# A change to a kernel

A Trainium2 kernel in raw Bass. Each change is traced through the code before it is run; then its result is given, and at the end why.

## The inputs

The reference program's inputs, by name, type and shape:

~~~text
x: float32 [16, 128, 128]
ctx_1024: float32 [16, 128, 128]
L0_xattn_igate_w: float32 [8, 384]
L0_xattn_igate_b: float32 [8]
L0_xattn_fgate_w: float32 [8, 384]
L0_xattn_fgate_b: float32 [8]
L0_xattn_ln_scale: float32 [128]
L0_ffn_k0: bool [256, 512]
L0_ffn_k1: bool [512, 512]
L0_ffn_k2: bool [512, 128]
L0_ffn_s0: float32 []
L0_ffn_s1: float32 []
L0_ffn_s2: float32 []
~~~

## The kernel

This version passes the check below. Parts that the changes do not touch are left out, as marked.

~~~python
from contextlib import ExitStack
import concourse.bass as bass
# ... lines 3 to 8 stand in the diff
B, S, D = 16, 128, 128
NH = 8
DH = D // NH
GB = 4
NG = B // GB
FG = 2
NF = B // FG
FFN_LAG = 5
SLOTS = B + FFN_LAG + 2
# ... lines 18 to 23 stand in the diff
ONE = DH
TOK = FG * S
XR = 3 * GB
# ... lines 27 to 43 stand in the diff
    return tuple([(i, m) for i, m in part if 0 <= i < NF] for part in (early, late))
SUMS = [at for n in range(SLOTS) for part in ffn_of_slot(n) for at in part]
HIDDEN_SUMS = [at for at in SUMS if at[1] < LAST]
def sums_to(f, m):
    return SUMS.index((f, m)) + 1
def hidden_to(f, m):
    return HIDDEN_SUMS.index((f, m)) + 1
def xattn_ffn(nc, x, ctx_in, igate_w, igate_b, fgate_w, fgate_b, ln_scale, k0, k1, k2, s0, s1, s2, running_max, out):
    with ExitStack() as stack:
        def sb(name, shape, dt=F32):
            return stack.enter_context(nc.sbuf_tensor(name, shape, dt))
        def ps(name, shape, dt=F32):
            return stack.enter_context(nc.psum_tensor(name, shape, dt))
        def sem(name):
            return stack.enter_context(nc.semaphore(name))
        ident = sb("ident", [128, 128])
        ident16 = sb("ident16", [128, 128], F16)
        gate_rows = sb("gate_rows", [2 * NH, 3 * D])
        wq = sb("wq", [128, 2, VW])
        wkv = sb("wkv", [128, 2, VW])
# ... lines 64 to 70 stand in the diff
        k0_in = sb("k0_in", [128, 2, F], U8)
        k1_in = sb("k1_in", [128, FT, F], U8)
        k2_in = sb("k2_in", [128, FT, D], U8)
        w0_half = sb("w0_half", [128, 2, F], F16)
        w0 = sb("w0", [128, F], F16)
        w1 = sb("w1", [128, FT, F], F16)
        w2 = sb("w2", [128, FT, D], F16)
        xs = sb("xs", [128, B, D])
        cs_in = sb("cs_in", [128, B, D])
        vals = sb("vals", [128, 2, GB, NH, VW])
        xn = sb("xn", [128, 2 * GB, D])
        st_q = sb("st_q", [128, GB, 6])
        mv_q = sb("mv_q", [128, GB, 2])
        ve_q = sb("ve_q", [128, GB])
        rs_q = sb("rs_q", [128, GB])
        qcT = sb("qcT", [128, 2, GB, 2, S])
        q_heads = sb("q_heads", [128, 2, GB, NH // 2, S])
        f_min = sb("f_min", [128, S])
        f_abs = sb("f_abs", [128, S])
        f_exp = sb("f_exp", [128, S])
# ... lines 91 to 97 stand in the diff
        maxb = sb("maxb", [128, 2, GB, NH, S])
        dmat = sb("dmat", [128, 2, NH, S])
        cmat = sb("cmat", [128, 2, NH, S])
        oT = sb("oT", [128, 2, 2, S])
        den = sb("den", [128, 2, NH])
        hatt = sb("hatt", [128, 2, D])
        st_h = sb("st_h", [128, 2, 6])
# ... lines 105 to 113 left out
        x2 = sb("x2", [128, 2, D])
        x2p = sb("x2p", [128, 2, 2, D], F16)
        x2T = sb("x2T", [128, 2, 2, TOK], F16)
        h1 = sb("h1", [128, FT, 2, TOK], F16)
        h2 = sb("h2", [128, FT, 2, TOK], F16)
        outb = sb("outb", [128, 2, FG, D])
# ... lines 120 to 126 stand in the diff
        gatew_loaded = sem("gatew_loaded")
        ffnw_loaded = sem("ffnw_loaded")
        ffns_loaded = sem("ffns_loaded")
        lns_loaded = sem("lns_loaded")
        ident_ready = sem("ident_ready")
        consts_ready = sem("consts_ready")
        q_heads_cleared = [sem(f"q_heads_cleared{p}") for p in range(2)]
# ... lines 134 to 138 left out
        w1_ready = sem("w1_ready")
        q_stats = sem("q_stats")
        q_rstd = sem("q_rstd")
        xn_ready = sem("xn_ready")
        vals_ready = sem("vals_ready")
        turned = sem("turned")
        turned_out = sem("turned_out")
        gates_ready = sem("gates_ready")
# ... lines 147 to 165 stand in the diff
        o_turned = sem("o_turned")
        o_read = sem("o_read")
        h_stats = sem("h_stats")
        h_centre = sem("h_centre")
        h_rstd = sem("h_rstd")
        x_stats = sem("x_stats")
# ... lines 172 to 177 left out
        x2T_ready = sem("x2T_ready")
# ... lines 179 to 181 left out
        out_ready = sem("out_ready")
        out_stored = [sem(f"out_stored{p}") for p in range(2)]
        dve_own = sem("dve_own")
        act_own = sem("act_own")
        pool_own = sem("pool_own")
        def group_rows(dram, g):
# ... lines 188 to 200 stand in the diff
                         outb[:, f % 2]).then_inc(out_stored[f % 2], 16)
        block = stack.enter_context(nc.Block())
        @block.sync
        def _(sp):
            def load_x(g):
                sp.dma_start(xs[:, GB * g:GB * (g + 1)], group_rows(x, g)).then_inc(x_loaded[g], 16)
            def load_ctx(g):
                sp.dma_start(cs_in[:, GB * g:GB * (g + 1)], group_rows(ctx_in, g)).then_inc(ctx_loaded[g], 16)
            load_x(0)
            for n, bias in enumerate((igate_b, fgate_b)):
                sp.dma_start(bias_in[:, n:n + 1], bias.rearrange("(h a) -> h a", a=1)).then_inc(gatew_loaded, 16)
            load_x(1)
            load_ctx(1)
            for k_dram, k_in in ((k0, k0_in), (k1, k1_in), (k2, k2_in)):
                sp.dma_start(k_in[:, :, :], k_dram.rearrange("(c p) n -> p c n", p=128)).then_inc(ffnw_loaded, 16)
            load_x(2)
            load_x(3)
            def spread_heads(g):
                sp.wait_ge(q_heads_cleared[g % 2], 1)
# ... lines 220 to 243 stand in the diff
                sp.wait_ge(out_stored[p], 16 * (NF // 2))
        @block.tensor
        def _(pe):
# ... lines 247 to 259 stand in the diff
                    pe.wait_ge(gatew_ready, 1)
                pe.wait_ge(turned_out, 2 * (g + 1))
                for n in range(2):
                    for part, w in enumerate((wq, wkv)):
                        for j in range(GB):
# ... lines 265 to 284 stand in the diff
                    if n >= 1:
                        pe.wait_ge(c_ready, 2 * (n - 1) + half + 1)
                    rows = slice(64 * half, 64 * (half + 1))
                    pe.matmul(pS[:, 4 * half:4 * half + 4].rearrange("p h s -> p (h s)"), qcT[rows, g % 2, j, 1],
                              q_heads[rows, g % 2, j].rearrange("p h s -> p (h s)"),
                              start=True, stop=True).then_inc(scores_ready, 1)
            def weigh(n):
                pe.wait_ge(vals_ready, n + 1)
                if n >= 1:
                    pe.wait_ge(o_read, n)
                for half in range(2):
                    pe.wait_ge(c_ready, 2 * n + half + 1)
                    for i in range(4):
                        h = 4 * half + i
                        last = pe.matmul(pO[32 * i:32 * i + VW, half], vals[:, n // GB % 2, n % GB, h],
                                         cmat[:, n % 2, h], start=True, stop=True)
                last.then_inc(pv_ready, 1)
            def turn_o(n):
                pe.wait_ge(oT_ready, n + 1)
                for half in range(2):
                    last = pe.transpose(pO[:, 2 + half], oT[:, n % 2, half], ident[:, :])
                last.then_inc(o_turned, 1)
            def turn_x2(n):
                f, j = divmod(n, FG)
                if j == 0 and f >= 2:
                    pe.wait_ge(x2T_ready, f - 1)
# ... lines 311 to 317 stand in the diff
                if at >= FB:
                    f_before, m_before = SUMS[at - FB]
                    if m_before == LAST:
                        pe.wait_ge(out_ready, f_before + 1)
                    else:
                        pe.wait_ge(ffn_low, hidden_to(f_before, m_before))
                bank = ffn_place(f, m)
                if m == LAST:
                    for j in range(FG):
                        for k in range(FT):
                            if j == 0 and k % FU == 0:
                                pe.wait_ge(ffn_low, hidden_to(f, LAST // 2 + k // FU))
                            for part in range(2):
                                last = pe.matmul(bank[:, 0, D * j:D * (j + 1)], h2[:, k, part, S * j:S * (j + 1)],
                                                 w2[:, k], start=(k == 0 and part == 0),
                                                 stop=(k == FT - 1 and part == 1))
                    last.then_inc(ffn_sums, 1)
                    return
                for u in range(FU):
                    tile = (FU * m + u) % FT
                    columns = slice(128 * tile, 128 * (tile + 1))
                    if m < LAST // 2:
                        if m == 0:
                            pe.wait_ge(w02_ready, 1)
                            pe.wait_ge(x2T_ready, f + 1)
                        for part in range(2):
# ... lines 344 to 350 stand in the diff
                            for part in range(2):
                                last = pe.matmul(bank[:, u], w1[:, k, columns], h1[:, k, part],
                                                 start=(k == 0 and part == 0), stop=(k == FT - 1 and part == 1))
                last.then_inc(ffn_sums, 1)
            def keep_busy(products):
                for _ in range(products):
                    pe.matmul(pF[FB - 1][:, 0, 0:128], ident[:, :], ident[:, :], start=True, stop=True)
            pe.wait_ge(ident_ready, 1)
            keep_busy(8)
            pe.wait_ge(consts_ready, 1)
            pe.wait_ge(gatew_loaded, 16 * 4)
            for part in range(3):
                last = pe.transpose(pF[0][0:D, 0, 2 * NH * part:2 * NH * (part + 1)], gate_rows[:, D * part:D * (part + 1)],
                                    ident[0:2 * NH, 0:2 * NH])
            for j in range(GB):
                last = pe.matmul(pF[0][32 * j:32 * j + VW, 0, 6 * NH:6 * NH + 2], ident[0:NH, 0:VW], bias_in[:, :], start=True, stop=True)
            last.then_inc(gatew_turned, 1)
            turn(0, 1)
            keep_busy(2)
# ... lines 370 to 385 stand in the diff
                early, late = ffn_of_slot(n)
                if prepare and k == 0 and n > 0:
# ... lines 388 to 399 stand in the diff
                    turn(g + 2, 0)
                for f, m in early:
                    ffn(f, m)
                if 0 <= n - 1 < B:
                    turn_o(n - 1)
                for f, m in late:
                    ffn(f, m)
        @block.scalar
        def _(act):
            own = [0]
            def step(ins):
                own[0] += 1
                ins.then_inc(act_own, 1)
                act.wait_ge(act_own, own[0])
            def turn_out(g, part):
# ... lines 415 to 438 stand in the diff
                act.activation(em_row(g), em_row(g), ACT.Copy, bias=EPS).then_inc(am_ready, 1)
            def decay(n, heads):
# ... lines 441 to 456 stand in the diff
            def take_o(n):
                act.wait_ge(pv_ready, n + 1)
                if n >= 2:
                    act.wait_ge(o_turned, n - 1)
                act.copy(oT[:, n % 2], pO[:, 0:2]).then_inc(oT_ready, 1)
            def x2_take_high(n):
# ... lines 463 to 465 left out
                act.copy(x2p[:, n % 2, 0], x2[:, n % 2]).then_inc(x2_high, 1)
# ... lines 467 to 472 left out
            act.dma_start(cs_in[:, 0:GB], group_rows(ctx_in, 0)).then_inc(ctx_loaded[0], 16)
            act.dma_start(gate_rows[0:NH, :], igate_w).then_inc(gatew_loaded, 16)
            act.dma_start(gate_rows[NH:2 * NH, :], fgate_w).then_inc(gatew_loaded, 16)
            act.dma_start(lns[:, :], ln_scale.rearrange("(a d) -> a d", a=1).broadcast_to([128, D])).then_inc(lns_loaded, 16)
            for i, s in enumerate((s0, s1, s2)):
                act.dma_start(s_in[:, i:i + 1], s.rearrange("(a d) -> a d", a=1).broadcast_to([128, 1])).then_inc(ffns_loaded, 16)
# ... lines 479 to 492 stand in the diff
                for f, m in ffn_of_slot(n - 1)[1]:
                    high(f, m)
# ... lines 495 to 520 stand in the diff
            def mark(ins):
                own[0] += 1
                ins.then_inc(dve_own, 1)
                return own[0]
            def step(ins):
                dve.wait_ge(dve_own, mark(ins))
            def q_statistics(n):
                if n >= B:
# ... lines 529 to 532 left out
            def q_moments(n, stats):
                if n >= B:
# ... lines 535 to 539 left out
            def norm_q(n):
                if n >= B:
# ... lines 542 to 546 left out
                dve.tensor_scalar(xn[:, n % (2 * GB)], xs[:, n], mv_q[:, n % GB, 0:1], rs_q[:, n % GB:n % GB + 1],
                                  ALU.subtract, ALU.mult).then_inc(xn_ready, 1)
            def forget_min(g):
                dve.wait_ge(gates_ready, g + 1)
                dve.tensor_scalar(f_min[:, :], pG[:, 1], gate_b[:, 1:2], 0.0, ALU.add, ALU.min).then_inc(f_min_ready, 1)
            def gate_scans(g):
                dve.wait_ge(f_ln_ready, g + 1)
# ... lines 554 to 574 stand in the diff
                    dve.wait_ge(pv_ready, n - 1)
                for half in range(2):
                    part = slice(4 * half, 4 * half + 4)
                    dve.wait_ge(scores_ready, 2 * n + half + 1)
                    dve.scalar_tensor_tensor(out=cmat[:, n % 2, part].rearrange("p h s -> p (h s)"),
                                             in0=pS[:, part].rearrange("p h s -> p (h s)"), scalar=QK_SCALE,
                                             in1=dmat[:, n % 2, part].rearrange("p h s -> p (h s)"),
                                             op0=ALU.mult, op1=ALU.mult).then_inc(c_ready, 1)
            def by_head(n):
                return pO[:, 2:4].rearrange("p a (i v) -> p (a i) v", v=VW)
            def normalizer_1(n):
                dve.wait_ge(o_turned, n + 1)
                dve.wait_ge(am_ready, n // GB + 1)
                return mark(dve.scalar_tensor_tensor(out=den[:, n % 2], in0=by_head(n)[:, :, ONE], scalar=EPS,
                                                     in1=em[:, n // GB % 2, n % GB, 0:NH],
                                                     op0=ALU.subtract, op1=ALU.max, reverse0=True))
            def normalizer_2(n, before):
                dve.wait_ge(dve_own, before)
                return mark(dve.scalar_tensor_tensor(out=den[:, n % 2], in0=by_head(n)[:, :, ONE], scalar=EPS,
                                                     in1=den[:, n % 2], op0=ALU.add, op1=ALU.max))
# ... lines 595 to 597 left out
            def head_out(n, before):
                dve.wait_ge(dve_own, before)
                dve.tensor_tensor(hatt[:, n % 2].rearrange("p (h d) -> p h d", d=DH), by_head(n)[:, :, 0:DH],
                                  den[:, n % 2].unsqueeze(2).broadcast_to([128, NH, DH]), ALU.mult).then_inc(o_read, 1)
# ... lines 602 to 607 left out
            def h_centred(n):
# ... lines 609 to 611 left out
                dve.scalar_tensor_tensor(out=hsc[:, n % 2], in0=hatt[:, n % 2], scalar=mv_h[:, n % 2, 0:1],
                                         in1=lns[:, :], op0=ALU.subtract, op1=ALU.mult).then_inc(h_centre, 1)
            def residual(n):
                if not 0 <= n < B:
# ... lines 616 to 620 left out
                dve.scalar_tensor_tensor(out=x1[:, n % XR], in0=hsc[:, n % 2], scalar=rs_h[:, n % 2:n % 2 + 1],
                                         in1=xs[:, n], op0=ALU.mult, op1=ALU.add).then_inc(x1_ready, 1)
# ... lines 623 to 628 left out
            def norm_x(n):
                if not 0 <= n < B:
# ... lines 631 to 633 left out
                dve.wait_ge(x_stats, n + 1)
                if n >= 2:
                    dve.wait_ge(x2_low, n - 1)
                dve.tensor_scalar(x2[:, e], x1[:, n % XR], mv_x[:, e, 0:1], rs_x[:, e:e + 1],
                                  ALU.subtract, ALU.mult).then_inc(x2_ready, 1)
            def take_x2T(f):
# ... lines 640 to 646 stand in the diff
                    if f >= 2:
                        dve.wait_ge(out_stored[f % 2], 16 * (f // 2))
                    dve.scalar_tensor_tensor(out=outb[:, f % 2].rearrange("p j d -> p (j d)"), in0=ffn_place(f, m)[:, 0],
                                             scalar=s_work[:, 7:8],
                                             in1=x1[:, FG * f % XR:FG * f % XR + FG].rearrange("p j d -> p (j d)"),
                                             op0=ALU.mult, op1=ALU.add).then_inc(out_ready, 1)
                    return
                dve.wait_ge(ffn_high, hidden_to(f, m))
                dve.scalar_tensor_tensor(out=hidden(f, m, 1), in0=ffn_place(f, m), scalar=0.0, in1=hidden(f, m, 0),
                                         op0=ALU.max, op1=ALU.subtract).then_inc(ffn_low, 1)
            def gate_cols(part):
                return pF[0][0:D, 0, 2 * NH * part:2 * NH * (part + 1)].rearrange("p (n h) -> p n h", n=2)
            dve.memset(q_heads[:, 0], 0.0).then_inc(q_heads_cleared[0], 1)
            step(dve.memset(wq[:, :, :], 0.0))
# ... lines 661 to 673 left out
            dve.wait_ge(gatew_turned, 1)
            step(dve.tensor_copy(gate_b[:, :], pF[0][:, 0, 6 * NH:6 * NH + 2]))
            step(dve.tensor_copy(wq[:, :, 0:NH], gate_cols(0)))
            step(dve.tensor_copy(wkv[:, :, 0:NH], gate_cols(1)))
            dve.tensor_tensor(wkv[:, :, 0:NH], gate_cols(2), wkv[:, :, 0:NH], ALU.add).then_inc(gatew_ready, 1)
            q_group(1)
# ... lines 680 to 690 stand in the diff
                before = ffn_of_slot(n - 1)[1]
                early, late = ffn_of_slot(n)
                behind = 0 <= n - 1 < B
                for f, m in before:
                    low(f, m)
                if prepare and k == 0 and n > 0:
                    forget_min(g + 1)
# ... lines 698 to 706 stand in the diff
                    take_x2T((n - FFN_LAG) // FG)
                q_at = q_statistics(n + 3 * GB)
                if behind:
                    at = normalizer_1(n - 1)
                if n >= 1:
                    norm_q(n + 3 * GB - 1)
# ... lines 713 to 720 left out
                if 0 <= n - 2 < B:
# ... lines 722 to 725 left out
                if 0 <= n - 2 < B:
# ... lines 727 to 734 left out
        def _(pool):
            own = [0]
            def step(ins):
                own[0] += 1
                ins.then_inc(pool_own, 1)
                pool.wait_ge(pool_own, own[0])
            def rstd(dst, var, work, scale):
                step(pool.tensor_scalar(work, var, LN_EPS, scale, ALU.add, ALU.mult))
                return pool.tensor_tensor(dst, work, minus_half[:, :], ALU.pow)
            def q_scale(n, count=1):
                if n >= B:
# ... lines 746 to 750 left out
                step(pool.tensor_scalar(ve_q[:, e:e + count], mv_q[:, e:e + count, 1], LN_EPS, None, ALU.add))
                pool.tensor_tensor(rs_q[:, e:e + count], ve_q[:, e:e + count],
                                   minus_half[:, :].broadcast_to([128, count]), ALU.pow).then_inc(q_rstd, count)
            def take_values(n):
                if n >= B:
                    return
                g, j = divmod(n, GB)
                if j == 0:
                    pool.wait_ge(ctx_loaded[g], 16)
# ... lines 760 to 774 stand in the diff
                if n >= 2:
                    pool.wait_ge(x1_ready, n - 1)
                rstd(rs_h[:, e:e + 1], mv_h[:, e, 1:2], ve_h[:, e:e + 1], 1.0).then_inc(h_rstd, 1)
            def x_scale(n):
                e = n % 2
                pool.wait_ge(x_stats, n + 1)
# ... lines 781 to 783 left out
            def x2_take_low(n):
                pool.wait_ge(x2_high, n + 1)
                pool.tensor_tensor(x2p[:, n % 2, 1], x2[:, n % 2], x2p[:, n % 2, 0], ALU.subtract).then_inc(x2_low, 1)
            def ffn_scalars():
                pool.wait_ge(ffns_loaded, 16 * 3)
                step(pool.tensor_scalar(s_work[:, 0:2], s_in[:, 0:2], 0.0, 2.0, ALU.is_ge, ALU.mult))
                step(pool.tensor_scalar(s_work[:, 0:2], s_work[:, 0:2], 1.0, None, ALU.subtract))
                step(pool.tensor_tensor(s_work[:, 2:4], s_work[:, 0:2], s_in[:, 0:2], ALU.mult))
                step(pool.tensor_scalar(s_work[:, 4:5], s_work[:, 0:1], W0_SCALE, None, ALU.mult))
                step(pool.tensor_scalar(s_work[:, 5:6], s_work[:, 1:2], 2.0 * W1_SCALE, None, ALU.mult))
                step(pool.tensor_scalar(s_work[:, 6:7], s_work[:, 1:2], -W1_SCALE, None, ALU.mult))
                step(pool.tensor_tensor(s_work[:, 7:8], s_work[:, 2:3], s_work[:, 3:4], ALU.mult))
                step(pool.tensor_tensor(s_work[:, 7:8], s_work[:, 7:8], s_in[:, 2:3], ALU.mult))
                pool.tensor_scalar(s_work[:, 7:8], s_work[:, 7:8], OUT_SCALE, None, ALU.mult).then_inc(ffns_ready, 1)
            def ffn_weights_0_2():
                pool.wait_ge(ffns_ready, 1)
                pool.wait_ge(ffnw_loaded, 16 * 3)
                for c in range(2):
                    step(pool.tensor_scalar(w0_half[:, c], k0_in[:, c], s_work[:, 4:5], None, ALU.mult))
                step(pool.tensor_tensor(w0[:, :], w0_half[:, 0], w0_half[:, 1], ALU.subtract))
                pool.tensor_scalar(w2[:, :, :], k2_in[:, :, :], 2.0, 1.0, ALU.mult, ALU.subtract).then_inc(w02_ready, 1)
            step(pool.memset(minus_half[:, :], -0.5))
            step(pool.memset(ident[:, :], 0.0))
            pool.affine_select(out=ident[:, :], in_=ident[:, :], compare_op=ALU.not_equal, fill=1.0, base=0,
# ... lines 808 to 816 stand in the diff
            pool.memset(q_heads[:, 1], 0.0).then_inc(q_heads_cleared[1], 1)
            q_scale(0, GB)
            ffn_scalars()
            q_scale(GB, GB)
            take_values(0)
            take_values(1)
            pool.wait_ge(m_ready, 1)
# ... lines 824 to 830 stand in the diff
                if 0 <= n - 3 < B:
                    x2_take_low(n - 3)
                q_scale(n + 3 * GB)
                if 0 <= n - 2 < B:
                    x_scale(n - 2)
                if 0 <= n - 1 < B:
# ... lines 837 to 839 left out
def kernel(**inputs):
# ... lines 841 to 845 left out
    for name in _INS:
        a = np.ascontiguousarray(inputs[name])
        arrays[f"in_{name}"] = a
        args.append(nc.dram_tensor(f"in_{name}", a.shape, mybir.dt.from_np(a.dtype), kind="ExternalInput").ap())
    running_max = nc.dram_tensor("running_max", [NG, 128, S], F32, kind="Internal").ap()
    out = nc.dram_tensor("out", [B, S, D], F32, kind="ExternalOutput").ap()
    xattn_ffn(nc, *args, running_max, out)
    result = run_bass_kernel_spmd(nc, [arrays], core_ids=[0])
    return result.results[0]["out"]
~~~

## The check

Each version is built for the chip and then run in the instruction-level simulator with its race detector on. The run must end, and the outputs must be finite and agree with the reference within bounds. A version can fail by a data race, a semaphore race, a deadlock, NaN or inf, wrong values, a read of memory that it has not written, or a refusal by the build. The simulator fills memory that was never written with NaN and refuses most reads of bytes that still belong to an earlier tile.

## Change 1, to the kernel above

~~~diff
--- before.py
+++ after.py
@@ -3,6 +3,7 @@
 from concourse import mybir
 F32 = mybir.dt.float32
 F16 = mybir.dt.float16
+BF16 = mybir.dt.bfloat16
 U8 = mybir.dt.uint8
 ALU = mybir.AluOpType
 ACT = mybir.ActivationFunctionType
@@ -18,6 +19,7 @@
 F = 512
 FT = F // 128
 FU = 2
+ACT_HEADS = 2
 FB = 3
 LAST = 2 * FT // FU
 VW = 32
@@ -27,17 +29,13 @@
 LN_EPS = 1e-5
 EPS = 1e-6
 LOWEST = -3.0e38
-DIRECT = (0, 1)
+DIRECT = GB
 NEVER = 1e30
 QK_SCALE = 1.0 / DH ** 0.5
 X2_SCALE = 2.0 ** 12
 W0_SCALE = 2.0 ** -4
 W1_SCALE = 2.0 ** -9
 OUT_SCALE = 8.0 / (X2_SCALE * W0_SCALE * W1_SCALE)
-def spread_to(n):
-    return sum(i not in DIRECT for i in range(n % (2 * GB), n + 1, 2 * GB))
-def masked_to(n):
-    return sum(i not in DIRECT for i in range(n + 1))
 def ffn_of_slot(n):
     f, r = divmod(n - FFN_LAG, FG)
     early, late = (([(f - 1, 3)], [(f, 0), (f, 1)]), ([(f - 1, LAST)], [(f, 2)]))[r]
@@ -64,7 +62,9 @@
         bias_in = sb("bias_in", [NH, 2])
         gate_b = sb("gate_b", [128, 2])
         lns = sb("lns", [128, D])
-        above = sb("above", [128, S])
+        ident_b = sb("ident_b", [128, 128], BF16)
+        above = sb("above", [128, S], BF16)
+        never = sb("never", [128, 2 * GB])
         minus_half = sb("minus_half", [128, 1])
         s_in = sb("s_in", [128, 3])
         s_work = sb("s_work", [128, 8])
@@ -91,7 +91,7 @@
         f_ln = sb("f_ln", [128, S])
         cumf = sb("cumf", [128, S])
         a_row = sb("a_row", [128, S])
-        max_row = sb("max_row", [128, 2, S])
+        max_row = sb("max_row", [128, 2, 2 * S])
         m_row = sb("m_row", [128, S])
         aT = sb("aT", [128, 2, GB, VW])
         em = sb("em", [128, 2, GB, VW])
@@ -120,7 +120,7 @@
         pG = ps("pG", [128, 4, S])
         pS = ps("pS", [128, NH, S])
         pO = ps("pO", [128, 4, S])
-        pX = ps("pX", [128, 2, 2, TOK], F16)
+        pX = ps("pX", [128, 2 * TOK], F32)
         pF = [ps(f"pF{i}", [128, 2, TOK], F32) for i in range(FB)]
         ctx_loaded = [sem(f"ctx_loaded{g}") for g in range(NG)]
         x_loaded = [sem(f"x_loaded{g}") for g in range(NG)]
@@ -147,19 +147,20 @@
         f_min_ready = sem("f_min_ready")
         f_ln_ready = sem("f_ln_ready")
         max_ready = sem("max_ready")
+        a_ready = sem("a_ready")
         m_ready = sem("m_ready")
         am_turned = sem("am_turned")
         aT_ready = sem("aT_ready")
         am_taken = sem("am_taken")
         am_ready = sem("am_ready")
         max_stored = sem("max_stored")
+        holes_filled = sem("holes_filled")
+        max_skewed = [[sem(f"max_skewed{p}{j}") for j in range(GB)] for p in range(2)]
         max_spread = [[sem(f"max_spread{p}{j}") for j in range(GB)] for p in range(2)]
         heads_spread = [sem(f"heads_spread{p}") for p in range(2)]
         scores_ready = sem("scores_ready")
         exp_ready = sem("exp_ready")
         direct_spread = sem("direct_spread")
-        direct_masked = sem("direct_masked")
-        masked = sem("masked")
         c_ready = sem("c_ready")
         pv_ready = sem("pv_ready")
         oT_ready = sem("oT_ready")
@@ -188,13 +189,31 @@
             return dram[GB * g:GB * (g + 1)].rearrange("b s d -> s b d")
         def ffn_place(f, m):
             return pF[SUMS.index((f, m)) % FB][:, :]
-        def direct_place(i, half):
-            if (i, half) == (1, 1):
-                return pO[:, :]
-            return pF[2 * i + half][:, :].rearrange("p a (h s) -> p (a h) s", s=S)
+        def direct_place(n, half):
+            bank = 2 * (n % 2) + half
+            if bank == FB:
+                return pX[:, :].rearrange("p (h s) -> p h s", s=S)
+            return pF[bank][:, :].rearrange("p a (h s) -> p (a h) s", s=S)
+        def turn_place(g, part):
+            if g == 1:
+                return pS[:, 0:4] if part == 1 else pS[:, 4:8]
+            return pG[:, :]
+        x2_turn = pX[:, :].bitcast(F16).rearrange("p (w e t) -> p w e t", w=2, e=2)
+        skewed = nc.dram_tensor("skewed", [2 * GB, (S + 1) * NH * S], F32, kind="Internal").ap()
+        padded_max = running_max.rearrange("(a b) (p q) s -> a (b p) (q s)", b=2, q=2)
+        def skew_runs(p, j):
+            return skewed[GB * p + j, 0:S * (NH * S + 1)].rearrange("(s c) -> s c", c=NH * S + 1)
+        def skew_rows(p, j):
+            return skewed[GB * p + j, 0:S * NH * S].rearrange("(s h t) -> s h t", h=NH, t=S)
+        def shifted_max(p, j):
+            rows = padded_max[p, 32 * j:32 * j + NH]
+            return bass.AP(tensor=rows.tensor, offset=rows.offset, ap=[[1, S], [2 * S, NH], [1, S]])
         def hidden(f, m, part):
             tile = FU * m % FT
             return (h1 if m < LAST // 2 else h2)[:, tile:tile + FU, part]
+        def spread_head(queue, g, h):
+            queue.dma_start(q_heads[DH * h:DH * (h + 1), g % 2, :, h % 4],
+                            qcT[DH * h:DH * (h + 1), g % 2, :, 0]).then_inc(heads_spread[g % 2], 16)
         def store(sp, f):
             sp.wait_ge(out_ready, f + 1)
             sp.dma_start(out[FG * f:FG * (f + 1)].rearrange("b s d -> s b d"),
@@ -220,24 +239,34 @@
                 if g >= 2:
                     sp.wait_ge(scores_ready, 2 * GB * (g - 1))
                 sp.wait_ge(turned_out, 2 * (g + 1))
-                for h in range(NH):
-                    sp.dma_start(q_heads[DH * h:DH * (h + 1), g % 2, :, h % 4],
-                                  qcT[DH * h:DH * (h + 1), g % 2, :, 0]).then_inc(heads_spread[g % 2], 16)
-            for g in range(NG):
-                spread_heads(g)
+                for h in range(ACT_HEADS if g == 0 else 0, NH):
+                    spread_head(sp, g, h)
+            spread_heads(0)
+            load_ctx(2)
+            load_ctx(3)
+            spread_heads(1)
+            sp.wait_ge(consts_ready, 1)
+            sp.dma_start(skewed[:, 0:S * (NH * S + 1)].rearrange("b (s c) -> s b c", c=NH * S + 1)[:, :, NH * S:],
+                         never[:, :].unsqueeze(2), allow_slow_non_contiguous=True).then_inc(holes_filled, 16)
+            for g in range(1, NG):
                 p = g % 2
                 sp.wait_ge(max_ready, g + 1)
-                sp.dma_start(running_max[g], max_row[:, p, :]).then_inc(max_stored, 16)
-                sp.wait_ge(max_stored, 16 * (g + 1))
-                if g >= 2:
+                if g >= 3:
+                    sp.wait_ge(max_skewed[p][GB - 1], 16 * (g // 2))
+                sp.dma_start(padded_max[p], max_row[:, p, :]).then_inc(max_stored, 16)
+                if g == 1:
+                    sp.wait_ge(holes_filled, 16)
+                sp.wait_ge(max_stored, 16 * g)
+                for j in range(GB):
+                    sp.dma_start(skew_runs(p, j)[:, 0:NH * S].rearrange("s (h t) -> s h t", t=S),
+                                 shifted_max(p, j)).then_inc(max_skewed[p][j], 16)
+                if g >= 3:
                     sp.wait_ge(exp_ready, GB * (g - 1))
                 for j in range(GB):
-                    if GB * g + j not in DIRECT:
-                        sp.dma_start(maxb[:, p, j], running_max[g:g + 1, 32 * j:32 * j + NH].broadcast_to(
-                            [128, NH, S])).then_inc(max_spread[p][j], 16)
-                if g == 0:
-                    load_ctx(2)
-                    load_ctx(3)
+                    sp.wait_ge(max_skewed[p][j], 16 * ((g + 1) // 2))
+                    sp.dma_start(maxb[:, p, j], skew_rows(p, j)).then_inc(max_spread[p][j], 16)
+                if g + 1 < NG:
+                    spread_heads(g + 1)
             for f in range(NF):
                 store(sp, f)
             for p in range(2):
@@ -247,13 +276,14 @@
             def turn(g, part):
                 if part == 1:
                     pe.wait_ge(ctx_loaded[g], 16)
-                    if g >= 1:
+                    if g >= 2:
                         pe.wait_ge(am_taken, g)
                 else:
                     pe.wait_ge(xn_ready, GB * (g + 1))
-                    pe.wait_ge(turned_out, 2 * g + 1)
+                    if g != 1:
+                        pe.wait_ge(turned_out, 2 * g + 1)
                 for n in range(GB * g, GB * (g + 1)):
-                    last = pe.transpose(pG[:, n % GB], cs_in[:, n] if part == 1 else xn[:, n % (2 * GB)], ident[:, :])
+                    last = pe.transpose(turn_place(g, part)[:, n % GB], cs_in[:, n] if part == 1 else xn[:, n % (2 * GB)], ident[:, :])
                 last.then_inc(turned, 1)
             def gates(g):
                 if g == 0:
@@ -265,20 +295,34 @@
                             last = pe.matmul(pG[32 * j:32 * j + VW, n], w[:, n, :], qcT[:, g % 2, j, part],
                                              start=(part == 0), stop=(part == 1))
                 last.then_inc(gates_ready, 1)
-            def turn_am(g):
+            def turn_a(g):
+                pe.wait_ge(a_ready, g + 1)
+                if g >= 1:
+                    pe.wait_ge(am_taken, g)
+                pe.transpose(pG[:, 2], a_row[:, :], ident[:, :]).then_inc(am_turned, 1)
+            def turn_m(g):
                 pe.wait_ge(m_ready, g + 1)
-                pe.transpose(pG[:, 2], a_row[:, :], ident[:, :])
                 pe.transpose(pG[:, 3], m_row[:, :], ident[:, :]).then_inc(am_turned, 1)
-            def spread_max(i, half):
-                g, j = divmod(DIRECT[i], GB)
-                pe.wait_ge(max_ready, g + 1)
-                for h in range(4 * half, 4 * half + 4):
-                    row = 32 * j + h
-                    last = pe.matmul(direct_place(i, half)[:, h % 4], ident[:, row:row + 1].broadcast_to([128, 128]),
-                                     max_row[:, g % 2], start=True, stop=True)
+            def bar(n):
+                if n >= 2:
+                    pe.wait_ge(exp_ready, n - 1)
+                for half in range(2):
+                    pe.matmul(direct_place(n, half), ident_b[:, :], above[:, :].unsqueeze(1).broadcast_to([128, 4, S]),
+                              start=True, stop=False)
+            def spread_max(pair, half):
+                pe.wait_ge(max_ready, 1)
+                for i in range(4):
+                    h = 4 * half + i
+                    for n in (2 * pair, 2 * pair + 1):
+                        rows = slice(32 * n, 32 * (n + 1))
+                        last = pe.matmul(direct_place(n, half)[:, i],
+                                         ident[rows, 32 * n + h:32 * n + h + 1].broadcast_to([32, 128]),
+                                         max_row[rows, 0, 0:S], start=False, stop=(i == 3))
                 last.then_inc(direct_spread, 1)
             def scores(n):
                 g, j = divmod(n, GB)
+                if n == 0:
+                    pe.wait_ge(turned_out, 4)
                 if j == 0:
                     pe.wait_ge(heads_spread[g % 2], 16 * NH * (g // 2 + 1))
                 for half in range(2):
@@ -311,7 +355,7 @@
                 pe.wait_ge(x2_high, n + 1)
                 pe.wait_ge(x2_low, n + 1)
                 for part in range(2):
-                    last = pe.transpose(pX[:, f % 2, part, S * j:S * (j + 1)], x2p[:, n % 2, part], ident16[:, :])
+                    last = pe.transpose(x2_turn[:, f % 2, part, S * j:S * (j + 1)], x2p[:, n % 2, part], ident16[:, :])
                 last.then_inc(x2_turned, 1)
             def ffn(f, m):
                 at = SUMS.index((f, m))
@@ -344,7 +388,7 @@
                             last = pe.matmul(bank[:, u], w0[:, columns], x2T[:, f % 2, part],
                                              start=(part == 0), stop=(part == 1))
                     else:
-                        pe.wait_ge(w1_ready, 1)
+                        pe.wait_ge(w1_ready, 2)
                         for k in range(FT):
                             if u == 0 and k % FU == 0:
                                 pe.wait_ge(ffn_low, hidden_to(f, k // FU))
@@ -370,16 +414,17 @@
             turn(0, 0)
             keep_busy(2)
             gates(0)
-            keep_busy(10)
+            turn(1, 1)
+            keep_busy(4)
+            bar(0)
+            bar(1)
+            turn(1, 0)
+            turn_a(0)
             spread_max(0, 0)
-            turn_am(0)
             spread_max(0, 1)
-            spread_max(1, 0)
-            spread_max(1, 1)
+            turn_m(0)
+            gates(1)
             scores(0)
-            turn(1, 1)
-            turn(1, 0)
-            gates(1)
             for n in range(SLOTS):
                 g, k = divmod(n, GB)
                 prepare = n < B and g + 1 < NG
@@ -388,12 +433,20 @@
                     gates(g + 1)
                 if 0 < n < B:
                     scores(n)
-                if prepare and (k == 1 and g > 0 or n == 2):
-                    turn_am(g + 1)
+                if prepare and (k == 1 and g > 0):
+                    turn_a(g + 1)
+                    turn_m(g + 1)
                 if k == 3 and g + 2 < NG:
                     turn(g + 2, 1)
                 if 0 <= n - 1 < B:
                     weigh(n - 1)
+                if n == 1:
+                    turn_a(1)
+                    turn_m(1)
+                    bar(2)
+                    bar(3)
+                    spread_max(1, 0)
+                    spread_max(1, 1)
                 if 0 <= n - 4 < B:
                     turn_x2(n - 4)
                 if k == 3 and g + 2 < NG:
@@ -415,24 +468,27 @@
                 act.wait_ge(turned, 2 * g + 2 - part)
                 if part == 1 and g >= 2:
                     act.wait_ge(scores_ready, 2 * GB * (g - 1))
-                act.copy(qcT[:, g % 2, :, part], pG[:, :]).then_inc(turned_out, 1)
+                act.copy(qcT[:, g % 2, :, part], turn_place(g, part)).then_inc(turned_out, 1)
             def gate_logs(g):
                 act.wait_ge(f_min_ready, g + 1)
                 step(act.activation(f_abs[:, :], pG[:, 1], ACT.Abs, bias=gate_b[:, 1:2]))
                 step(act.activation(f_exp[:, :], f_abs[:, :], ACT.Exp, scale=-1.0))
                 act.activation(f_ln[:, :], f_exp[:, :], ACT.Ln, bias=1.0).then_inc(f_ln_ready, 1)
-            def ffn_weights_1():
+            def ffn_weights_1(part):
                 act.wait_ge(ffns_ready, 1)
                 act.wait_ge(ffnw_loaded, 16 * 3)
-                act.activation(w1[:, :, :], k1_in[:, :, :], ACT.Identity, bias=s_work[:, 6:7],
+                rows = slice(2 * part, 2 * part + 2)
+                act.activation(w1[:, rows, :], k1_in[:, rows, :], ACT.Identity, bias=s_work[:, 6:7],
                                scale=s_work[:, 5:6]).then_inc(w1_ready, 1)
             def em_row(g):
                 return em[:, g % 2].rearrange("p j h -> p (j h)")
-            def gate_out(g):
-                act.wait_ge(am_turned, g + 1)
+            def take_a(g):
+                act.wait_ge(am_turned, 2 * g + 1)
+                act.copy(aT[:, g % 2].rearrange("p j h -> p (j h)"), pG[:, 2]).then_inc(aT_ready, 1)
+            def take_m(g):
+                act.wait_ge(am_turned, 2 * g + 2)
                 if g >= 2:
                     act.wait_ge(o_read, GB * (g - 1))
-                act.copy(aT[:, g % 2].rearrange("p j h -> p (j h)"), pG[:, 2]).then_inc(aT_ready, 1)
                 act.activation(em_row(g), pG[:, 3], ACT.Exp, scale=-1.0).then_inc(am_taken, 1)
             def em_guard(g):
                 act.wait_ge(am_taken, g + 1)
@@ -441,16 +497,17 @@
                 if n >= B:
                     return
                 g, j = divmod(n, GB)
-                if n in DIRECT:
-                    act.wait_ge(direct_masked, 2 * DIRECT.index(n) + heads[-1] // 4 + 1)
+                if n < DIRECT:
+                    act.wait_ge(direct_spread, 2 * (n // 2) + heads[0] // 4 + 1)
                 if heads[0] == 0:
                     act.wait_ge(aT_ready, g + 1)
-                    if n not in DIRECT:
-                        act.wait_ge(masked, masked_to(n))
+                    if n >= DIRECT:
+                        act.wait_ge(max_spread[g % 2][j], 16 * ((g + 1) // 2))
                     if n >= 2:
                         act.wait_ge(c_ready, 2 * (n - 1))
                 for h in heads:
-                    last = act.activation(dmat[:, n % 2, h], maxb[:, g % 2, j, h], ACT.Exp,
+                    source = direct_place(n, h // 4)[:, h % 4] if n < DIRECT else maxb[:, g % 2, j, h]
+                    last = act.activation(dmat[:, n % 2, h], source, ACT.Exp,
                                           bias=aT[:, g % 2, j, h:h + 1], scale=-1.0)
                 if heads[-1] == NH - 1:
                     last.then_inc(exp_ready, 1)
@@ -479,14 +536,20 @@
             act.wait_ge(consts_ready, 1)
             turn_out(0, 1)
             turn_out(0, 0)
+            for h in range(ACT_HEADS):
+                if h == 0:
+                    act.wait_ge(q_heads_cleared[0], 1)
+                    act.wait_ge(turned_out, 2)
+                spread_head(act, 0, h)
             gate_logs(0)
-            ffn_weights_1()
-            gate_out(0)
+            turn_out(1, 1)
+            turn_out(1, 0)
+            take_a(0)
             decay(0, range(NH // 2))
             decay(0, range(NH // 2, NH))
-            turn_out(1, 1)
-            turn_out(1, 0)
+            take_m(0)
             em_guard(0)
+            gate_logs(1)
             for n in range(SLOTS):
                 g, k = divmod(n, GB)
                 prepare = n < B and g + 1 < NG
@@ -495,26 +558,27 @@
                 if prepare and k == 0 and n > 0:
                     gate_logs(g + 1)
                 if prepare and k == 1 and g > 0:
-                    gate_out(g + 1)
+                    take_a(g + 1)
+                    take_m(g + 1)
                     em_guard(g + 1)
-                if n == 1:
-                    take_o(0)
                 if k == 3 and g + 2 < NG:
                     turn_out(g + 2, 1)
-                if 1 <= n - 1 < B:
+                if 0 <= n - 1 < B:
                     take_o(n - 1)
                 if k == 3 and g + 2 < NG:
                     turn_out(g + 2, 0)
                 if n == 2:
-                    gate_out(1)
+                    take_a(1)
+                    take_m(1)
                     em_guard(1)
-                decay(n + 1, range(NH))
+                for half in range(2):
+                    decay(n + 1, range(4 * half, 4 * half + 4))
                 for f, m in ffn_of_slot(n)[0]:
                     high(f, m)
                 if 0 <= n - 3 < B:
                     x2_take_high(n - 3)
-                if n == 0:
-                    gate_logs(1)
+                if n in (1, 2):
+                    ffn_weights_1(n - 1)
         @block.vector
         def _(dve):
             own = [0]
@@ -554,21 +618,18 @@
                 dve.wait_ge(f_min_ready, g + 1)
                 step(dve.tensor_tensor_scan(cumf[:, :], f_min[:, :], f_ln[:, :], 0.0, ALU.add, ALU.subtract))
                 if g >= 1:
-                    dve.wait_ge(am_turned, g)
-                step(dve.scalar_tensor_tensor(out=a_row[:, :], in0=pG[:, 0], scalar=gate_b[:, 0:1], in1=cumf[:, :],
-                                              op0=ALU.add, op1=ALU.subtract))
-                if g >= 2:
-                    dve.wait_ge(max_stored, 16 * (g - 1))
-                dve.tensor_tensor_scan(max_row[:, g % 2], a_row[:, :], a_row[:, :], LOWEST,
+                    dve.wait_ge(am_turned, 2 * g)
+                dve.scalar_tensor_tensor(out=a_row[:, :], in0=pG[:, 0], scalar=gate_b[:, 0:1], in1=cumf[:, :],
+                                         op0=ALU.add, op1=ALU.subtract).then_inc(a_ready, 1)
+                dve.wait_ge(a_ready, g + 1)
+                if g == 2:
+                    dve.wait_ge(direct_spread, 4)
+                if g >= 3:
+                    dve.wait_ge(max_stored, 16 * (g - 2))
+                dve.tensor_tensor_scan(max_row[:, g % 2, 0:S], a_row[:, :], a_row[:, :], LOWEST,
                                        ALU.max, ALU.max).then_inc(max_ready, 1)
                 dve.wait_ge(max_ready, g + 1)
-                dve.tensor_tensor(m_row[:, :], cumf[:, :], max_row[:, g % 2], ALU.add).then_inc(m_ready, 1)
-            def direct_mask(i, half):
-                g, j = divmod(DIRECT[i], GB)
-                dve.wait_ge(direct_spread, 2 * i + half + 1)
-                dve.wait_ge(consts_ready, 1)
-                dve.tensor_tensor(maxb[:, g % 2, j, 4 * half:4 * half + 4], direct_place(i, half),
-                                  above[:, :].unsqueeze(1).broadcast_to([128, 4, S]), ALU.max).then_inc(direct_masked, 1)
+                dve.tensor_tensor(m_row[:, :], cumf[:, :], max_row[:, g % 2, 0:S], ALU.add).then_inc(m_ready, 1)
             def make_c(n):
                 dve.wait_ge(exp_ready, n + 1)
                 if n >= 2:
@@ -640,7 +701,7 @@
                 dve.wait_ge(x2_turned, FG * (f + 1))
                 if f >= 2:
                     dve.wait_ge(ffn_sums, sums_to(f - 2, LAST // 2 - 1))
-                dve.tensor_copy(x2T[:, f % 2], pX[:, f % 2]).then_inc(x2T_ready, 1)
+                dve.tensor_copy(x2T[:, f % 2], x2_turn[:, f % 2]).then_inc(x2T_ready, 1)
             def low(f, m):
                 if m == LAST:
                     dve.wait_ge(ffn_sums, sums_to(f, m))
@@ -680,11 +741,8 @@
             forget_min(0)
             norm_group(1)
             gate_scans(0)
-            direct_mask(0, 0)
-            direct_mask(0, 1)
-            direct_mask(1, 0)
-            direct_mask(1, 1)
             q_group(2)
+            forget_min(1)
             for n in range(SLOTS):
                 g, k = divmod(n, GB)
                 prepare = n < B and g + 1 < NG
@@ -698,9 +756,8 @@
                 if n < B:
                     make_c(n)
                 if n == 0:
-                    forget_min(1)
+                    gate_scans(1)
                     norm_group(2)
-                    gate_scans(1)
                 if prepare and k == 0 and n > 0:
                     gate_scans(g + 1)
                 if (n - FFN_LAG) % FG == 0 and 0 <= n - FFN_LAG < B:
@@ -760,15 +817,6 @@
                 if n >= 2 * GB:
                     pool.wait_ge(pv_ready, n - 2 * GB + 1)
                 pool.tensor_copy(vals[:, g % 2, j, :, 0:DH], cs_in[:, n].rearrange("p (h d) -> p h d", d=DH)).then_inc(vals_ready, 1)
-            def mask(n):
-                if n >= B:
-                    return
-                g, j = divmod(n, GB)
-                if n in DIRECT:
-                    return
-                pool.wait_ge(max_spread[g % 2][j], 16 * spread_to(n))
-                pool.affine_select(out=maxb[:, g % 2, j], in_=maxb[:, g % 2, j], compare_op=ALU.is_ge, fill=NEVER,
-                                   base=0, pattern=[[0, NH], [1, S]], channel_multiplier=-1).then_inc(masked, 1)
             def h_scale(n):
                 e = n % 2
                 pool.wait_ge(h_stats, n + 1)
@@ -808,9 +856,12 @@
                                pattern=[[-1, 128]], channel_multiplier=1).then_inc(ident_ready, 1)
             pool.wait_ge(ident_ready, 1)
             step(pool.tensor_copy(ident16[:, :], ident[:, :]))
+            step(pool.tensor_copy(ident_b[:, :], ident[:, :]))
             step(pool.memset(above[:, :], NEVER))
-            step(pool.affine_select(out=above[:, :], in_=above[:, :], compare_op=ALU.is_gt, fill=LOWEST,
+            step(pool.affine_select(out=above[:, :], in_=above[:, :], compare_op=ALU.is_gt, fill=0.0,
                                     base=0, pattern=[[-1, S]], channel_multiplier=1))
+            step(pool.memset(max_row[:, :, S:], NEVER))
+            step(pool.memset(never[:, :], NEVER))
             step(pool.memset(vals[:, :, :, :, DH:VW], 0.0))
             pool.memset(vals[:, :, :, :, ONE:ONE + 1], 1.0).then_inc(consts_ready, 1)
             pool.wait_ge(consts_ready, 1)
@@ -824,7 +875,6 @@
             ffn_weights_0_2()
             q_scale(2 * GB, GB)
             for n in range(SLOTS):
-                mask(n + 2)
                 if n < 2:
                     take_values(n + 2)
                 take_values(n + GB)
~~~

### Trace

1. Hunks in order.
- Names: `BF16`, `ACT_HEADS = 2`, `DIRECT = GB` (items 0..3 direct). `spread_to` and `masked_to` go.
- SBUF: `ident_b`, bf16 `above`, `never`; `max_row` grows to `[128, 2, 2*S]` (+1 KiB).
- PSUM: `pX` becomes fp32 `[128, 512]`, still one bank.
- Semaphores: `a_ready`, `holes_filled`, `max_skewed` come; `direct_masked`, `masked` go.
- Helpers: `direct_place`, `turn_place` (group 1 in `pS`), `x2_turn`, DRAM `skewed`, `padded_max`, `skew_runs`, `skew_rows`, `shifted_max`, `spread_head`.
- SP: heads 2..7 for group 0, hole fill, skewed DRAM path for g = 1..3.
- PE: `turn` waits loosened for g = 1; `turn_am` split into `turn_a`, `turn_m`; `bar` and accumulating `spread_max`; new prologue and slot-1 work.
- ACT: two head DMAs, `take_a`, `take_m`, `decay` reading PSUM, `w1` in two parts.
- DVE: `gate_scans` waits, no `direct_mask`, `gate_scans(1)` in slot 0. Pool: new constants, no `mask`.

2. Does the skew give the right mask? A run stores padded[h][s+t] at flat 1025s+128h+t. For s+t < 128 this is row s, head h, column s+t, holding the maximum. For s+t >= 128 it is the next head's column s+t-128, below s, holding NEVER; from h=7 it falls in row s+1, head 0. The hole at 1025s+1024 is row s+1, head 0, column s, filled from `never`. The largest source index is 254 of 256, and 128*1025 = 131200 fits in 132096. All 131072 elements read are written. Closed.

3. Are the DRAM buffers reused safely? Groups 1, 2, 3 use p = 1, 0, 1. At g=3 the padded store waits `max_skewed[1][3]` >= 16, and SP already waited for the other j at g=1. The group-1 reads of `skewed` have no direct SP wait, but `max_ready` 4 comes from `gate_scans(3)` in slot 8 after `make_c(8)`, which needs `exp_ready` 9, hence `decay(4..7)` and `max_spread[1][j]`. `max_stored` is 16, 32, 48 against waits `16*g`; `gate_scans(3)` needs 16. `max_spread` targets 16, 16, 32 agree on both sides. Pad columns are written before `consts_ready`, which SP waits for. Closed.

4. Does SP deadlock? `spread_heads(2)` needs `scores_ready` 8 and `turned_out` 6, both in slot 3, after group 1's `maxb` DMAs are issued. `spread_heads(3)` needs 16 and 8, from slot 7, after group 2's DMAs. Stores begin after `max_ready` 4 in slot 8, before outb is reused for f=2. Heads for group 0: two from ACT plus six from SP give 128, the full wait. Closed.

5. Direct path. `bar(0)` writes `pF[0]`, `pF[1]`; `bar(1)` writes `pF[2]`, `pX`. The weight reads of `pF[0]` ended before `gatew_ready`, awaited in `gates(0)`. `spread_max` adds with `start=False` after each bank's `start=True`, so the bits are set. Row tiles 0/32/64/96 go with banks by n, so two different 32-row tiles of one pair never share a bank. `bar(2)` needs `exp_ready` 1 and `bar(3)` 2, the earlier readers. Counts 1..4 of `direct_spread` match `decay` waits 1,2,1,2,3,4,3,4. Group 2 overwrites `max_row[:,0]` only after 4. The bf16 barrier is 0 or about 1e30, and exp gives 0 there.

6. `pX` reuse: `turn_x2(0)` waits `x2_high` 1, which ACT gives in slot 3, after `decay(3)` in slot 2. The first `ffn` waits `x2T_ready`. Closed. `w1_ready` reaches 2 in slots 1 and 2, before `ffn(0,2)` in slot 6.

7. Is the prologue live? DVE `forget_min(1)` waits `gates_ready` 2. PE reaches `gates(1)` after `m_ready` 1. ACT `gate_logs(1)` follows `take_m(0)`. PE slot 1 `turn_a(1)` needs `a_ready` 2 and `am_taken` 1, both reachable. `bar(3)` needs `decay(1)`, in ACT slot 0. No cycle.

8. `pG` is `[128, 4, S]` fp32: 4*128*4 = 2048 bytes, one bank. Before, both transposes went out under one `am_turned`, and `turn(1, 1)` waited `am_taken` before PE touched `pG` again. Now `turn` waits `am_taken` only `if g >= 2`, and group 1 turns into `pS`. What guards `gates(1)`? It waits `turned_out` 4, and ACT performs `turn_out(1, 0)` before `take_a(0)`. So 4 is reached before ACT has read `pG[:, 2]` or `pG[:, 3]`.

9. PE: `turn_m(0)` raises `am_turned` to 2, then `gates(1)` writes `pG[..., 0:2]` at once. ACT: `take_a(0)`, eight activations of `decay(0)`, then `take_m(0)` reads `pG[:, 3]`. PE waits for nothing from that read. Columns differ, so no byte is overwritten, but bank and all four quadrants are the same. The Trainium skill's page "PSUM — Partial Sum Buffer" says a TensorE write and a ScalarE read on one bank and quadrant at once are a collision even at disjoint columns, and that guarding must be by bank.

10. Is there a second such pair? `turn_a` signals `am_turned` 2g+1 and ACT copies `pG[:, 2]`; PE `turn_m(g)` waits only `m_ready`, a DVE increment that does not depend on ACT. So `turn_m` may write `pG[:, 3]` during that copy, for every g. DVE `forget_min(1)` after `gates_ready` 2 can also read the bank during `take_m(0)`. Data order is otherwise sound: `a_ready` 1 shows `pG[:, 0]` read, and `gate_scans(g)` waits `am_turned` 2g before rewriting `a_row`.

11. Do same-engine reuses close? `take_a(2)` overwrites `aT[:, 0]` in slot 5; `decay(5)` in slot 4 waited `c_ready` 8, which implies `exp_ready` 4. Closed. PSUM is 1+2+1+1+3 = 8 banks. The bf16 operands are legal for PE; columns i < 3 never get a `stop=True`, and on hardware last_mm has no effect by the skill's PSUM page.

12. Weighing: arithmetic, counts and liveness hold. What remains is the `pG` bank, first with `take_a(0)` against `turn_m(0)`, then `take_m(0)` against `gates(1)`. Neither pair is ordered by any semaphore, though actual overlap on a chip depends on timing. The forecast is a PSUM bank conflict; the main doubt is whether the detector reports disjoint columns.

Verdict before the run: it fails with a data race (chance of passing: 39 in 100).

### Result

The version failed with a data race.

~~~text
PsumBankConflict: PSUM bank conflict (core 0): PE WRITE(pG) and the earlier Activation READ(pG) both use PSUM bank 0, partitions 0-31, and nothing orders them: the earlier instruction is Activation instruction #17 and engine PE is only synchronized with Activation instructions through #14.
Prior Instruction I-1382 : ACT TensorCopy wait:S[am_turned]>=1 out=[dt.float32@aT_set:[[256, 128], [1, 128]]] in=[dt.float32@pG_set+256:[[512, 128], [1, 128]]]  update:S[aT_ready]++1
Current Instruction I-264 :  PE Matmult wait:S[m_ready]>=1 out=[dt.float32@pG_set+384:[[512, 128], [1, 128]]] in=[dt.float32@ident_set:[[128, 128], [1, 128]], dt.float32@m_row_set:[[128, 128], [1, 128]]] start_tensor_calc=True stop_tensor_calc=True is_transpose=True tile_size=(128, 128) tile_position=(0, 0)  update:S[am_turned]++1
~~~

## Trying a fix

Steps 9 and 10 found it. `PE WRITE(pG)` is `turn_m(0)`, at offset 384; Activation instruction #17 is the copy of `take_a(0)`, at offset 256, released by `am_turned` 1. `take_a` has to wait for both transposes, and `gates(1)` for `am_taken` 1, which also orders `forget_min(1)`. A PE wait on `aT_ready` would deadlock group 1 through `take_o(1)`.

~~~diff
--- before.py
+++ after.py
@@ -287,4 +287,6 @@
                 last.then_inc(turned, 1)
             def gates(g):
+                if g == 1:
+                    pe.wait_ge(am_taken, g)
                 if g == 0:
                     pe.wait_ge(gatew_ready, 1)
@@ -484,5 +486,5 @@
                 return em[:, g % 2].rearrange("p j h -> p (j h)")
             def take_a(g):
-                act.wait_ge(am_turned, 2 * g + 1)
+                act.wait_ge(am_turned, 2 * g + 2)
                 act.copy(aT[:, g % 2].rearrange("p j h -> p (j h)"), pG[:, 2]).then_inc(aT_ready, 1)
             def take_m(g):
~~~

Both transposes now precede either ACT read of `pG`, and `gates(1)` follows `take_m(0)`; later groups have `am_taken` in `turn`. `turn_m(0)` needs only DVE's `m_ready`, and the `direct_spread` counts that `decay(0)` needs come from PE before `gates(1)`, so neither wait closes a cycle. Increment 2g+3 of `am_turned` stays behind `am_taken` g+1. The main risk is a second fault, in the skewed DMA path or the direct banks, that this early stop hid. Chance of passing: 80 in 100.

The patched version passed the check.

The run confirms both waits together; no run tested the one in `gates` alone, and the patched version was not run on a chip. It cures the fault by ordering the accesses. It gives up the early `take_a(0)`: that copy and `decay(0)` now follow `turn_m(0)`. `gates(1)`, with `scores(0)` behind it, now follows `take_m(0)`. For g = 1 the new wait in `take_a` adds no order, because `take_o(1)` before it already waits for `weigh(1)`, which stands behind `turn_m(1)` on PE. For g = 2 and 3 it gives up only the overlap of the copy with `turn_m`. The deadlock through `take_o(1)` was argued from the code, not run. It rules out a PE wait on `aT_ready` for group 1 only, where none is needed; in `turn_m` of the other groups such a wait would also order the pair, so "has to wait" says too much. That variant was not run either.

## Why change 1 failed

The deciding rule is to guard PSUM by bank and quadrant, not by column; it stands in the Trainium skill's PSUM page. Before the change, `turn_am` issued both transposes under one increment and `gate_out` read only afterwards, while `turn(1, 1)` waited `am_taken` 1 ahead of `gates(1)`. By that page a chip would be harmed if the accesses overlap: an error and wrong reads even at disjoint columns. Not run on a chip.

The trace in hindsight. Step 10 names the reported pair, `turn_m` against `take_a`, and step 12 ranks it first. Step 10 errs in "a DVE increment that does not depend on ACT": `m_ready` follows `f_ln_ready` from `gate_logs`; it does not depend on the copy. Its "for every g" is also false for g = 1: ACT reaches `take_a(1)` only after `take_o(1)`, which waits `pv_ready` 2 from `weigh(1)`, and PE issues that after `turn_m(1)`. The result settles the doubt in step 12: the detector objects to disjoint columns of one bank. Step 9's pair, `take_m(0)` against `gates(1)`, and step 10's `forget_min(1)` overlap were not reported, since the run stopped earlier; the patched version orders both by the `am_taken` wait in `gates(1)`.

To carry over. When one semaphore increment after two PE writes to a PSUM bank is split into two, check that the reader released by the first is ordered against the second write, by bank and quadrant and not by column.
